# A change to a kernel

A Trainium2 kernel in Tile. Each change is traced through the code before it is run; then its result is given, and at the end why.

## The inputs

The reference program's inputs, by name, type and shape:

~~~text
x: float32 [128, 128, 256]
adj: int32 [128, 128, 128]
L0_gnn_W: float32 [256, 256]
L0_gnn_a_src: float32 [4, 64]
L0_gnn_a_dst: float32 [4, 64]
L1_gnn_weight: float32 [3, 256, 256]
L1_gnn_w_ih: float32 [768, 256]
L1_gnn_w_hh: float32 [768, 256]
L1_gnn_b_ih: float32 [768]
L1_gnn_b_hh: float32 [768]
L2_gnn_adj: float32 [1]
L2_gnn_weight: float32 [4, 256, 256]
L2_gnn_bias: float32 [256]
L3_gnn_W: float32 [256, 256]
L3_gnn_a: float32 [1, 512]
~~~

## The kernel

This version passes the check below.

~~~python
from contextlib import ExitStack
import concourse.bass as bass
import concourse.tile as tile
from concourse import mybir
from concourse.bass import ts
from concourse.masks import make_identity
from concourse._compat import with_exitstack
F32 = mybir.dt.float32
BF16 = mybir.dt.bfloat16
I32 = mybir.dt.int32
AF = mybir.ActivationFunctionType
ALU = mybir.AluOpType
AX = mybir.AxisListType
P = 128
N = 128
D = 256
C = D // P
H, F = 4, 64
L = 3
R = 4
Q = 32
G = 4
GATES, OTHERS = 4, 4
EPS = 1e-5
SLOPE = 0.2
NEG = -1e30
SEL = {"r": 0, "z": 1, "nh": 2, "ni": 2}
TERMS = {"r": {"h0", "h1", "a0", "a1"}, "z": {"h0", "h1", "a0", "a1"}, "nh": {"h0", "h1"}, "ni": {"a0", "a1"}}
AHEAD, BEHIND = 1, 1
STEPS = """
tttttttttttttttttttttttttttttttttttttttttttttttttttttttttttttttttttttttttttttttttttttttttttttttttttt
ttttttttttttttttttttlllhhhhhhhhhhhhhhhhhhhhhhhhhhhhhhhhhhhhhhhhhhhhhhhhhhhhhhhhhhhhhhhhhhhhhhhhhhhhh
hhhhhhhhhhhhhhhhhhhhhhhhhhhhhhhhhhhhhhhhhhhbbbbbbbbbbbbbbbbbbbbbbbbbbbbbbbbbbbbbbbbbbbbbbbbbbbbbbbbb
bbbbbbbbbbbbbbbbbbbbbbbbbbbbbbbbbbbbbbbbbbbbbbbbbbbbbbbbbbbbbbbbbbbbbbbbbbbbbbbbbbbbbbbbbbbbbbbbbbbb
bbbbbbbbbbbbbbbbbbbbbbbbbbbbbbbbbbbbbbbbbbbm
"""
LETTERS = {"b": ("b", 0), "h": ("h", 1), "l": ("l", 1), "m": ("l", 0), "t": ("t", -1)}
ORDER = [LETTERS[s] for s in STEPS if s in LETTERS]
@with_exitstack
def kernel_body(ctx: ExitStack, tc: tile.TileContext, a: dict, out: bass.AP):
    nc = tc.nc
    x, adj = a["x"], a["adj"]
    B = x.shape[0]
    NG = B // G
    cp = ctx.enter_context(tc.tile_pool(name="const", bufs=1))
    sp = ctx.enter_context(tc.tile_pool(name="work", bufs=1))
    dp = ctx.enter_context(tc.tile_pool(name="scratch", bufs=2, space=bass.MemoryType.DRAM))
    pp = ctx.enter_context(tc.tile_pool(name="psum", bufs=1, space=bass.MemoryType.PSUM))
    def bank(*shape, tag="ps"):
        t = pp.tile([P, 512], F32, tag=tag, name=tag, bufs=GATES if tag == "gate" else OTHERS)
        n = 1
        for s in shape:
            n *= s
        if len(shape) == 1:
            return t[:, :n]
        names = "abcd"[: len(shape)]
        sizes = {k: s for k, s in zip(names[1:], shape[1:])}
        return t[:, :n].rearrange(f"p ({' '.join(names)}) -> p {' '.join(names)}", **sizes)
    def matmul(ps, lhsT, rhs, start=True, stop=True):
        nc.tensor.matmul(ps, lhsT, rhs, start=start, stop=stop)
    def transpose(ps, src):
        nc.tensor.transpose(ps, src, ident)
    ident = cp.tile([P, P], F32, tag="ident", name="ident")
    make_identity(nc, ident)
    neghalf = cp.tile([P, G], F32, tag="neghalf", name="neghalf")
    nc.gpsimd.memset(neghalf, -0.5)
    negone = cp.tile([P, 1], F32, tag="negone", name="negone")
    nc.gpsimd.memset(negone, -1.0)
    unmet = cp.tile([P, NG], F32, tag="unmet", name="unmet")
    def squares(t, src):
        for b in range(P // Q):
            nc.sync.dma_start(
                t[ts(b, Q)].rearrange("r (i s) -> r i s", s=Q),
                src.rearrange("(i r) m -> r i m", r=Q)[:, :, ts(b, Q)],
            )
    def load_adj(st):
        st["adj"] = sp.tile([P, G, N], I32, tag="adj", name=f"adj_{st['g']}", bufs=5)
        nc.sync.dma_start(st["adj"], adj[st["graphs"]].rearrange("g n m -> n g m"))
    def load_rows(st):
        st["x0"] = sp.tile([P, G, D], F32, tag="x0", name=f"x0_{st['g']}")
        nc.sync.dma_start(st["x0"], x[st["graphs"]].rearrange("g n d -> n g d"))
    def load_x_squares(st):
        st["x0s"] = sp.tile([P, C, G * N], F32, tag="x0s", name=f"x0s_{st['g']}")
        for c in range(C):
            squares(st["x0s"][:, c, :], x[st["graphs"]].rearrange("g n d -> (g n) d")[:, ts(c, P)])
    def load_adj_squares(st):
        st["adj_s"] = sp.tile([P, G * N], I32, tag="adj_s", name=f"adj_s_{st['g']}")
        squares(st["adj_s"], adj[st["graphs"]].rearrange("g n m -> (g n) m"))
    def loads(st):
        for load in (load_x_squares, load_adj, load_rows, load_adj_squares):
            if st["g"] != 0 or load is load_adj_squares:
                load(st)
            yield
    def state(g):
        return {"g": g, "graphs": slice(g * G, (g + 1) * G), "relations": 1, "first": g == 0, "last": g == NG - 1}
    states = {0: state(0)}
    w0 = cp.tile([P, C, D + 2 * H], F32, tag="w0", name="w0")
    nc.sync.dma_start(w0[:, :, :D], a["L0_gnn_W"].rearrange("(c p) o -> p c o", p=P))
    vec = sp.tile([P, 4, D], F32, tag="y", name="vec", bufs=2)
    nc.sync.dma_start(vec[:, 0, :], a["L0_gnn_a_src"].rearrange("h f -> (h f)").partition_broadcast(P))
    nc.sync.dma_start(vec[:, 1, :], a["L0_gnn_a_dst"].rearrange("h f -> (h f)").partition_broadcast(P))
    load_x_squares(states[0])
    load_adj(states[0])
    w1 = []
    for l, tag in enumerate(("hr", "xb", "x3T")):
        w1.append(sp.tile([P, C, D], F32, tag=tag, name=f"w1_{l}"))
        nc.sync.dma_start(w1[l], a["L1_gnn_weight"][l].rearrange("(c p) o -> p c o", p=P))
    wih = []
    for e, tag in enumerate(("wh3", "x2")):
        wih.append(sp.tile([P, 3 * D], F32, tag=tag, name=f"wih_{e}"))
        nc.sync.dma_start(wih[e], a["L1_gnn_w_ih"][e * P : (e + 1) * P, :])
    load_rows(states[0])
    whh = cp.tile([P, C, 3 * D], F32, tag="whh", name="whh")
    nc.sync.dma_start(whh, a["L1_gnn_w_hh"].rearrange("(c p) o -> p c o", p=P))
    bih = cp.tile([P, 3 * C], F32, tag="bih", name="bih")
    nc.sync.dma_start(bih, a["L1_gnn_b_ih"])
    bhh = cp.tile([P, 3 * C], F32, tag="bhh", name="bhh")
    nc.sync.dma_start(bhh, a["L1_gnn_b_hh"])
    w3 = cp.tile([P, C, D + 2], F32, tag="w3", name="w3")
    nc.sync.dma_start(w3[:, :, :D], a["L3_gnn_W"].rearrange("(c p) o -> p c o", p=P))
    nc.sync.dma_start(vec[:, 2, :], a["L3_gnn_a"][0, :D].partition_broadcast(P))
    nc.sync.dma_start(vec[:, 3, :], a["L3_gnn_a"][0, D:].partition_broadcast(P))
    w2 = cp.tile([P, C, D], F32, tag="w2", name="w2")
    def load_w2(t, r):
        nc.sync.dma_start(t, a["L2_gnn_weight"][r].rearrange("(c p) o -> p c o", p=P))
        return t
    load_w2(w2, 0)
    b2 = cp.tile([P, D], F32, tag="b2", name="b2")
    nc.sync.dma_start(b2, a["L2_gnn_bias"].partition_broadcast(P))
    for i in range(4):
        for c in range(C):
            w, nh = (w0, H) if i < 2 else (w3, 1)
            prod = sp.tile([P, D], F32, tag="n", name=f"prod_{c}_{i}", bufs=2)
            nc.vector.tensor_mul(prod, w[:, c, :D], vec[:, i, :])
            lo = D + i % 2 * nh
            nc.vector.tensor_reduce(w[:, c, lo : lo + nh], prod.rearrange("p (h f) -> p h f", h=nh), AX.X, ALU.add)
    identb = cp.tile([P, P], BF16, tag="identb", name="identb")
    nc.vector.tensor_copy(identb, ident)
    picks = {}
    for S in (G * H, G):
        one = sp.tile([3 * S, S], F32, tag="pick", name=f"one_{S}", bufs=2)
        nc.vector.tensor_add(one, ident[: 3 * S, :S], ident[: 3 * S, S : 2 * S])
        nc.vector.tensor_add(one, one, ident[: 3 * S, 2 * S : 3 * S])
        picks[S] = cp.tile([3 * S, S, P], BF16, tag=f"pick{S}", name=f"pick_{S}")
        nc.vector.tensor_copy(picks[S], one.unsqueeze(2).to_broadcast([3 * S, S, P]))
    bhalf = cp.tile([P, 2 * C], F32, tag="bhalf", name="bhalf")
    nc.vector.tensor_add(bhalf, bih[:, : 2 * C], bhh[:, : 2 * C])
    nc.vector.tensor_scalar(bhalf, bhalf, 0.5, None, ALU.mult)
    bhn = cp.tile([P, C], F32, tag="bhn", name="bhn")
    nc.vector.tensor_scalar(bhn, bhh[:, 2 * C :], 0.5, None, ALU.mult)
    wc = cp.tile([P, L, C, 3 * D], F32, tag="wc", name="wc")
    def fold_weights():
        for l in range(L):
            w1T = sp.tile([P, C, D], F32, tag="agT", name=f"w1T_{l}", bufs=4)
            for e in range(C):
                ps = bank(C, P)
                for c in range(C):
                    transpose(ps[:, c, :], w1[l][:, c, ts(e, P)])
                nc.scalar.copy(w1T[:, e, :].rearrange("p (c d) -> p c d", c=C), ps)
            for c in range(C):
                for lo, hi in ((0, 512), (512, 3 * D)):
                    ps = bank(hi - lo)
                    for e in range(C):
                        matmul(ps, w1T[:, e, ts(c, P)], wih[e][:, lo:hi], start=e == 0, stop=e == C - 1)
                    nc.vector.tensor_copy(wc[:, l, c, lo:hi], ps)
    def to_dram(name, *parts):
        d = dp.tile([sum(part.shape[1] for part in parts) * P, P], F32, tag="turn", name=f"d_{name}", bufs=4)
        lo = 0
        for part in parts:
            hi = lo + part.shape[1] * P
            nc.sync.dma_start(d[lo:hi].rearrange("(k p) m -> p k m", p=P), part)
            lo = hi
        return d
    def from_dram(name, d):
        t = sp.tile([P, d.shape[0]], F32, tag="sq", name=f"sq_{name}", bufs=4)
        squares(t, d)
        return t
    def turn_rows(st, x, tag, name, bufs, by_pe):
        if by_pe:
            yield
            yield
            t = sp.tile([P, C, G * N], F32, tag=tag, name=name, bufs=bufs)
            for c in range(C):
                ps = bank(G, N)
                for g in range(G):
                    transpose(ps[:, g, :], x[:, g, ts(c, P)])
                nc.scalar.copy(t[:, c, :].rearrange("p (g n) -> p g n", g=G), ps)
        else:
            d = to_dram(name, *(x[:, :, ts(c, P)] for c in range(C)))
            yield
            s = from_dram(name, d)
            yield
            t = sp.tile([P, C, G * N], F32, tag=tag, name=name, bufs=bufs)
            nc.vector.transpose(t.rearrange("p c m -> p (c m)"), s)
        st[tag] = t
        yield
    def layernorm(y, st, name, bufs=1):
        g0 = st["g"]
        sums = sp.tile([P, G, 6], F32, tag="st", name=f"st_{name}_{g0}", bufs=2)
        mv = sp.tile([P, G, 2], F32, tag="mv", name=f"mv_{name}_{g0}", bufs=2)
        rs = sp.tile([P, G], F32, tag="rs", name=f"rs_{name}_{g0}", bufs=2)
        mr = sp.tile([P, G], F32, tag="mr", name=f"mr_{name}_{g0}", bufs=2)
        def half(k):
            for g in range(k, k + 2):
                nc.vector.bn_stats(sums[:, g, :], y[:, g, :])
        def rest():
            for g in range(G):
                nc.vector.bn_aggr(mv[:, g, :], sums[:, g, :])
            nc.vector.tensor_scalar(rs, mv[:, :, 1], EPS, None, ALU.add)
            nc.gpsimd.tensor_tensor(rs, rs, neghalf[:, :G], ALU.pow)
            yield
            nc.vector.scalar_tensor_tensor(mr, mv[:, :, 0], -1.0, rs, ALU.mult, ALU.mult)
            yield
            o = sp.tile([P, G, D], F32, tag=name, name=f"{name}_{g0}", bufs=bufs)
            for g in range(G):
                nc.scalar.activation(
                    o[:, g, :], y[:, g, :], AF.Identity, bias=mr[:, g : g + 1], scale=rs[:, g : g + 1]
                )
                if g % 2:
                    yield
            st[name] = o
        return half, rest
    def residual_elu_norm(y, xin, st, name, layer, bufs=1):
        g0 = st["g"]
        half, rest = layernorm(y, st, name, bufs)
        halves = [slice(k, k + 2) for k in range(0, G, 2)]
        ts_ = []
        for s in halves:
            t = sp.tile([P, 2, D], F32, tag="elu", name=f"elu_{layer}_{g0}_{s.start}", bufs=2)
            ts_.append(t)
            nc.vector.tensor_scalar(t, y[:, s], 0.0, None, ALU.min)
            yield
            nc.scalar.activation(t, t, AF.Exp)
            yield
        for s, t in zip(halves, ts_):
            nc.vector.scalar_tensor_tensor(t, y[:, s], 0.0, t, ALU.max, ALU.add)
            nc.vector.scalar_tensor_tensor(y[:, s], t, -1.0, xin[:, s], ALU.add, ALU.add)
            yield
            half(s.start)
            yield
        yield from rest()
    def softmax_unscaled(em, nm, den, cols):
        nc.vector.scalar_tensor_tensor(em, em, SLOPE, em, ALU.mult, ALU.max)
        nc.vector.tensor_reduce(nm[:, cols], em, AX.X, ALU.max, negate=True)
        yield
        for r, i in enumerate(range(cols.start, cols.stop)):
            nc.scalar.activation(
                em[:, r, :], em[:, r, :], AF.Exp, bias=nm[:, i : i + 1], accum_out=den[:, i : i + 1]
            )
            if r % 4 == 3:
                yield
    def as_rows(st, cols, name):
        h = cols.shape[2]
        t = sp.tile([P, 3, G, h], BF16, tag="split", name=f"split_{name}", bufs=2)
        r = sp.tile([P, G, h], F32, tag="rest", name=f"rest_{name}", bufs=2)
        nc.vector.tensor_copy(t[:, 0], cols)
        nc.vector.tensor_sub(r, cols, t[:, 0])
        nc.vector.tensor_copy(t[:, 1], r)
        nc.vector.tensor_sub(t[:, 2], r, t[:, 1])
        yield
        k = 3 * G * h
        ps = pp.tile([P, 1024], BF16, tag="ps", name="psb", bufs=OTHERS)[:k, :N]
        nc.tensor.transpose(ps, t.rearrange("p k g h -> p (k g h)"), identb)
        yield
        st["rows"] = sp.tile([k, N], BF16, tag="rows", name=f"rows_{name}", bufs=2)
        nc.scalar.copy(st["rows"], ps)
        yield
    def absent(adj_t, name):
        nbias = sp.tile([P, G, N], F32, tag="nbias", name=f"nbias_{name}", bufs=2)
        nc.vector.tensor_scalar(nbias, adj_t, 0.0, NEG, ALU.is_le, ALU.mult)
        return nbias
    def head(st):
        g0, adj_t = st["g"], st["adj"]
        by_pe = st["first"]
        xT = sp.tile([P, C, G * N], F32, tag="x0T", name=f"x0T_{g0}")
        nc.vector.transpose(xT.rearrange("p c m -> p (c m)"), st["x0s"].rearrange("p c m -> p (c m)"))
        yield
        nbias = absent(adj_t, f"0_{g0}")
        yield
        if st["relations"] < R:
            above = sp.tile([P, G, N], F32, tag="adj_T", name=f"above_{g0}")
            nc.scalar.activation(above, adj_t, AF.Relu, bias=negone, accum_out=unmet[:, g0 : g0 + 1])
        yield
        wh = sp.tile([P, G, D + 2 * H], F32, tag="wh0", name=f"wh0_{g0}")
        for g in range(G):
            ps = bank(D + 2 * H)
            for c in range(C):
                matmul(ps, xT[:, c, ts(g, N)], w0[:, c, :], start=c == 0, stop=c == C - 1)
            yield
            nc.scalar.copy(wh[:, g, :], ps)
            yield
        yield from as_rows(st, wh[:, :, D + H :], f"0_{g0}")
        rows = st["rows"]
        nm = sp.tile([P, G * H], F32, tag="nm", name=f"nm0_{g0}", bufs=2)
        den = sp.tile([P, G * H], F32, tag="den", name=f"den0_{g0}", bufs=2)
        ems = []
        for k in range(0, G, 2):
            em = sp.tile([P, 2, H, N], F32, tag="em", name=f"em0_{g0}_{k}", bufs=2)
            for g in range(k, k + 2):
                ps = bank(H, N)
                for h in range(H):
                    matmul(ps[:, h, :], picks[G * H][:, g * H + h, :], rows)
                yield
                for h in range(H):
                    nc.vector.scalar_tensor_tensor(
                        em[:, g - k, h, :], ps[:, h, :], wh[:, g, D + h : D + h + 1], nbias[:, g, :], ALU.add, ALU.add
                    )
                yield
            blocks = em.rearrange("p g h n -> p (g h) n")
            yield from softmax_unscaled(blocks, nm, den, slice(k * H, (k + 2) * H))
            ems.append(em if by_pe else to_dram(f"em0_{g0}_{k}", blocks))
            yield
        for i, k in enumerate(range(0, G, 2)):
            if not by_pe:
                ems[i] = from_dram(f"em0_{g0}_{k}", ems[i])
            yield
        y = sp.tile([P, G, D], F32, tag="y", name=f"y0_{g0}", bufs=2)
        nc.vector.reciprocal(den, den)
        yield
        for i, k in enumerate(range(0, G, 2)):
            aT = sp.tile([P, 2, H, N], F32, tag="aT", name=f"aT0_{g0}_{k}", bufs=2)
            if by_pe:
                for j in range(2):
                    ps = bank(H, N)
                    for h in range(H):
                        transpose(ps[:, h, :], ems[i][:, j, h, :])
                    nc.vector.tensor_copy(aT[:, j], ps)
            else:
                nc.vector.transpose(aT.rearrange("p g h n -> p (g h n)"), ems[i])
            yield
            cols = slice(k * H, (k + 2) * H)
            ps = bank(2, H, F)
            for j in range(2):
                for h in range(H):
                    matmul(ps[:, j, h, :], aT[:, j, h, :], wh[:, k + j, ts(h, F)])
            yield
            nc.vector.tensor_tensor(
                y[:, k : k + 2, :].rearrange("p g (h f) -> p (g h) f", h=H),
                ps.rearrange("p g h f -> p (g h) f"),
                den[:, cols].unsqueeze(2).to_broadcast([P, 2 * H, F]),
                ALU.mult,
            )
            yield
        yield from residual_elu_norm(y, st["x0"], st, "x1", "0", bufs=2)
        st["edge"] = sp.tile([P, G, N], F32, tag="edge", name=f"edge_{g0}", bufs=2)
        nc.vector.tensor_scalar(st["edge"], adj_t, 0.0, None, ALU.not_equal)
        yield
        yield from turn_rows(st, st["x1"], "hT", f"h0T_{g0}", 3, by_pe)
    def neighbours(src, edge, name, into, c):
        ps = bank(G, N)
        for g in range(G):
            matmul(ps[:, g, :], src[:, g, :], edge[:, g, :])
        yield
        into[c] = sp.tile([P, G * N], F32, tag="agT", name=name, bufs=4)
        nc.vector.tensor_copy(into[c], ps.rearrange("p g n -> p (g n)"))
        yield
    def body(st):
        g0, x1, edge, hT = st["g"], st["x1"], st["edge"], st["hT"]
        agT = {}
        for c in range(C):
            yield from neighbours(x1[:, :, ts(c, P)], edge, f"agT0{c}_{g0}", agT, c)
        turns = None
        for l in range(L):
            hn = sp.tile([P, C, G * N], F32, tag="hT", name=f"h{l + 1}T_{g0}", bufs=3)
            ag_next = {}
            def turn(c, hn=hn, into=ag_next, l=l):
                if l == L - 1:
                    return
                ps = bank(G, N)
                for g in range(G):
                    transpose(ps[:, g, :], hn[:, c, ts(g, N)])
                yield
                hN = sp.tile([P, G, N], F32, tag="hN", name=f"h{l + 1}N{c}_{g0}", bufs=2)
                nc.scalar.copy(hN, ps)
                yield
                yield from neighbours(hN, edge, f"agT{l + 1}{c}_{g0}", into, c)
            late = []
            for c in range(C):
                gate = {}
                n = sp.tile([P, G * N], F32, tag="n", name=f"n{l}{c}_{g0}", bufs=2)
                d = sp.tile([P, G * N], F32, tag="d", name=f"d{l}{c}_{g0}", bufs=2)
                def part(name, *terms, c=c, gate=gate, l=l, hT=hT, agT=agT):
                    fresh = name not in gate
                    if fresh:
                        gate[name] = bank(G * N, tag="gate"), {"h0", "h1", "a0", "a1"} & TERMS[name]
                    ps, left = gate[name]
                    for term in terms:
                        k = int(term[1])
                        w, v = (whh, hT[:, k, :]) if term[0] == "h" else (wc[:, l], agT[k])
                        left.remove(term)
                        matmul(ps, w[:, k, ts(SEL[name] * C + c, P)], v, start=fresh, stop=not left)
                        fresh = False
                def sigmoid(name, col, c=c, gate=gate, l=l):
                    t = sp.tile([P, G * N], F32, tag="rz", name=f"{name}{l}{c}_{g0}", bufs=3)
                    nc.scalar.activation(t, gate[name][0], AF.Tanh, bias=bhalf[:, col : col + 1], scale=0.5)
                    return t
                def new(c=c, gate=gate, n=n, sigmoid=sigmoid):
                    tr = sigmoid("r", c)
                    yield
                    nc.scalar.activation(n, gate["nh"][0], AF.Identity, bias=bhn[:, c : c + 1], scale=0.5)
                    yield
                    nc.vector.scalar_tensor_tensor(n, tr, 1.0, n, ALU.add, ALU.mult)
                    yield
                def new_rest(c=c, gate=gate, n=n, d=d, hT=hT):
                    nc.vector.tensor_add(n, n, gate["ni"][0])
                    yield
                    nc.scalar.activation(n, n, AF.Tanh, bias=bih[:, 2 * C + c : 2 * C + c + 1])
                    yield
                    nc.gpsimd.tensor_sub(d, hT[:, c, :], n)
                    yield
                def update(c=c, d=d, n=n, hn=hn, sigmoid=sigmoid):
                    tz = sigmoid("z", C + c)
                    yield
                    nc.vector.scalar_tensor_tensor(d, tz, 1.0, d, ALU.add, ALU.mult)
                    nc.vector.scalar_tensor_tensor(hn[:, c, :], d, 0.5, n, ALU.mult, ALU.add)
                    yield
                if c == 0 and l > 0:
                    part("r", "h0", "a0")
                    yield
                    part("nh", "h0")
                    part("ni", "a0")
                    yield
                    yield from late_update
                    part("z", "h0", "a0")
                    yield
                    turned = late_turn
                    next(turned)
                    yield
                    part("r", "h1")
                    part("nh", "h1")
                    yield
                    next(turned)
                    yield
                    part("z", "h1")
                    yield
                    next(turned)
                    yield
                    next(turned)
                    yield
                    part("r", "a1")
                    yield
                    yield from new()
                    part("ni", "a1")
                    yield
                    yield from new_rest()
                    part("z", "a1")
                    yield
                else:
                    part("r", "h0", "h1")
                    yield
                    if c > 0:
                        yield from late_update
                    part("r", "a0", "a1")
                    yield
                    turned = late_turn if c > 0 else iter(())
                    for _ in turned:
                        yield
                        break
                    part("nh", "h0", "h1")
                    yield
                    yield from new()
                    for _ in turned:
                        yield
                        break
                    part("ni", "a0", "a1")
                    yield
                    yield from new_rest()
                    yield from turned
                    part("z", "h0", "h1")
                    yield
                    part("z", "a0", "a1")
                    yield
                late_update, late_turn = update(), turn(c)
            hT, agT = hn, ag_next
        yield from late_update
        st["h"] = hT
    def tail(st):
        g0, x1, hT, adj_t, relations = st["g"], st["x1"], st["h"], st["adj"], st["relations"]
        y = sp.tile([P, G, D], F32, tag="y", name=f"y1_{g0}", bufs=2)
        for c in range(C):
            ps = bank(G, N)
            for g in range(G):
                transpose(ps[:, g, :], hT[:, c, ts(g, N)])
            yield
            nc.vector.tensor_add(y[:, :, ts(c, P)], ps, x1[:, :, ts(c, P)])
            yield
        half, rest = layernorm(y, st, "x2")
        for k in range(0, G, 2):
            half(k)
            yield
        yield from rest()
        x2 = st["x2"]
        xb = sp.tile([P, G, D], F32, tag="xb", name=f"xb_{g0}")
        for g in range(G):
            nc.gpsimd.tensor_add(xb[:, g, :], x2[:, g, :], b2)
        yield
        adj_T = sp.tile([P, G, N], I32, tag="adj_T", name=f"adj_T_{g0}")
        nc.vector.transpose(adj_T.rearrange("p g n -> p (g n)"), st["adj_s"])
        y = sp.tile([P, G, D], F32, tag="y", name=f"y2_{g0}", bufs=2)
        half, rest = layernorm(y, st, "x3", bufs=2)
        step = G // relations
        for k in range(0, G, step):
            rel = sp.tile([P, step, relations, N], F32, tag="rel", name=f"rel_{g0}_{k}")
            for r in range(relations):
                nc.vector.tensor_scalar(rel[:, :, r, :], adj_T[:, k : k + step, :], float(r + 1), None, ALU.is_equal)
            yield
            hr = sp.tile([P, C, step, relations, N], F32, tag="hr", name=f"hr_{g0}_{k}")
            for c in range(C):
                ps = bank(step, relations, N)
                for g in range(k, k + step):
                    matmul(ps[:, g - k], x2[:, g, ts(c, P)], rel[:, g - k])
                yield
                nc.scalar.copy(hr[:, c], ps)
                yield
            for pair in range(k, k + step, 2):
                graphs = range(pair, min(pair + 2, k + step))
                ps = bank(len(graphs), D)
                for i in graphs:
                    for r in range(relations):
                        w = w2 if r == 0 else load_w2(sp.tile([P, C, D], F32, tag="w2r", name=f"w2r_{r}_{i}"), r)
                        for c in range(C):
                            matmul(
                                ps[:, i - pair, :],
                                hr[:, c, i - k, r, :],
                                w[:, c, :],
                                start=r == 0 and c == 0,
                                stop=r == relations - 1 and c == C - 1,
                            )
                yield
                s = slice(graphs.start, graphs.stop)
                nc.vector.tensor_add(y[:, s, :], ps, xb[:, s, :])
                yield
        for k in range(0, G, 2):
            half(k)
            yield
        yield from rest()
        x3 = st["x3"]
        nbias = absent(adj_t, f"3_{g0}")
        yield
        yield from turn_rows(st, x3, "x3T", f"x3T_{g0}", 1, st["last"])
        xT = st["x3T"]
        wh = sp.tile([P, G, D + 2], F32, tag="wh3", name=f"wh3_{g0}")
        for g in range(G):
            ps = bank(D + 2)
            for c in range(C):
                matmul(ps, xT[:, c, ts(g, N)], w3[:, c, :], start=c == 0, stop=c == C - 1)
            yield
            nc.scalar.copy(wh[:, g, :], ps)
            yield
        yield from as_rows(st, wh[:, :, D + 1 :], f"3_{g0}")
        em = sp.tile([P, G, N], F32, tag="em3", name=f"em3_{g0}")
        nm = sp.tile([P, G], F32, tag="nm", name=f"nm3_{g0}", bufs=2)
        den = sp.tile([P, G], F32, tag="den", name=f"den3_{g0}", bufs=2)
        ps = bank(G, N)
        for g in range(G):
            matmul(ps[:, g, :], picks[G][:, g, :], st["rows"])
        yield
        for g in range(G):
            nc.vector.scalar_tensor_tensor(
                em[:, g, :], ps[:, g, :], wh[:, g, D : D + 1], nbias[:, g, :], ALU.add, ALU.add
            )
        yield
        yield from softmax_unscaled(em, nm, den, slice(0, G))
        nc.vector.reciprocal(den, den)
        yield
        aT = sp.tile([P, G, N], F32, tag="aT3", name=f"aT3_{g0}")
        ps = bank(G, N)
        for g in range(G):
            transpose(ps[:, g, :], em[:, g, :])
        yield
        nc.scalar.copy(aT, ps)
        yield
        y = sp.tile([P, G, D], F32, tag="y", name=f"y3_{g0}", bufs=2)
        for k in range(0, G, 2):
            ps = bank(2, D)
            for g in range(k, k + 2):
                matmul(ps[:, g - k, :], aT[:, g, :], wh[:, g, :D])
            yield
            nc.vector.tensor_tensor(
                y[:, k : k + 2, :], ps, den[:, k : k + 2].unsqueeze(2).to_broadcast([P, 2, D]), ALU.mult
            )
            yield
        yield from residual_elu_norm(y, x3, st, "o", "3")
        nc.sync.dma_start(out[st["graphs"]].rearrange("g n d -> n g d"), st["o"])
        yield
    running = {}
    def advance(which, g):
        if not 0 <= g < NG:
            return
        st = states.setdefault(g, state(g))
        if (which, g) not in running:
            running[which, g] = {"l": loads, "h": head, "b": body, "t": tail}[which](st)
        next(running[which, g], None)
    for p in range(-AHEAD, NG + BEHIND):
        if p == 0:
            fold_weights()
        for which, ahead in ORDER:
            advance(which, p + ahead)
    last = {}
    for i in nc.cur_bb.bb.instructions:
        if i.engine in last and i.opcode != "TilePoolBoundary":
            tc.add_manual_dep(
                i,
                last[i.engine].name,
                mybir.DependencyInfo(mybir.DependencyClass.NoSync, mybir.DependencyReason.DATA),
                reason="in the order written",
            )
        if i.opcode != "TilePoolBoundary":
            last[i.engine] = i
    total = sp.tile([P, 1], F32, tag="total", name="total")
    nc.vector.tensor_reduce(total, unmet, AX.X, ALU.add)
    ones = sp.tile([P, 1], F32, tag="ones", name="ones")
    nc.vector.memset(ones, 1.0)
    ps = bank(1)
    matmul(ps[:1, :], total, ones)
    again = sp.tile([1, 1], I32, tag="again", name="again")
    nc.vector.tensor_scalar(again, ps[:1, :], 0.0, None, ALU.is_gt)
    redo = nc.values_load(again[:1, :1], min_val=0, max_val=1)
    with tc.If(redo > 0):
        with tc.For_i(0, B, G) as first:
            graphs = bass.ds(first, G)
            st = {"g": "all", "graphs": graphs, "relations": R, "first": False, "last": False}
            for stage in (loads, head, body, tail):
                for _ in stage(st):
                    pass
_INS = [
    "x", "adj", "L0_gnn_W", "L0_gnn_a_src", "L0_gnn_a_dst", "L1_gnn_weight", "L1_gnn_w_ih", "L1_gnn_w_hh",
    "L1_gnn_b_ih", "L1_gnn_b_hh", "L2_gnn_weight", "L2_gnn_bias", "L3_gnn_W", "L3_gnn_a",
]
_OUT = ((128, 128, 256), "float32")
def kernel(**inputs):
    import numpy as _np
    import concourse.bacc as _bacc
    import concourse.tile as _tile
    from concourse import mybir as _mybir
    from concourse.bass_utils import run_bass_kernel_spmd as _run
    laid = {name: _np.asarray(inputs[name]) for name in _INS}
    for name in ("L1_gnn_w_ih", "L1_gnn_w_hh", "L3_gnn_W"):
        laid[name] = laid[name].T
    for name in ("L1_gnn_b_ih", "L1_gnn_b_hh"):
        laid[name] = laid[name].reshape(-1, P).T
    nc = _bacc.Bacc("TRN2", target_bir_lowering=False, num_devices=1)
    arrays, args = {}, {}
    for name in _INS:
        v = _np.ascontiguousarray(laid[name])
        arrays[f"in_{name}_dram"] = v
        args[name] = nc.dram_tensor(
            f"in_{name}_dram", v.shape, _mybir.dt.from_np(v.dtype), kind="ExternalInput"
        ).ap()
    shape, dtype = _OUT
    out = nc.dram_tensor("out_0_dram", shape, _mybir.dt.from_np(_np.dtype(dtype)), kind="ExternalOutput").ap()
    with _tile.TileContext(nc) as tc:
        kernel_body(tc, args, out)
    r = _run(nc, [arrays], core_ids=[0])
    return r.results[0]["out_0_dram"]
~~~

## The check

Each version is built for the chip and then run in the instruction-level simulator with its race detector on. The run must end, and the outputs must be finite and agree with the reference within bounds. A version can fail by a data race, a semaphore race, a deadlock, NaN or inf, wrong values, a read of memory that it has not written, or a refusal by the build. The simulator fills memory that was never written with NaN and refuses most reads of bytes that still belong to an earlier tile. Tile gives a tile its slot at its first write; tiles of one tag take their slots in the order in which the code first writes them, while other ready work may be reordered; a deadlock over slots is found when the kernel is built.

## Change 1, to the kernel above

~~~diff
--- before.py
+++ after.py
@@ -46,8 +46,12 @@
     sp = ctx.enter_context(tc.tile_pool(name="work", bufs=1))
     dp = ctx.enter_context(tc.tile_pool(name="scratch", bufs=2, space=bass.MemoryType.DRAM))
     pp = ctx.enter_context(tc.tile_pool(name="psum", bufs=1, space=bass.MemoryType.PSUM))
+    taken = {}
+    def ring(pool, shape, dtype, tag, name, bufs):
+        k = taken[tag] = (taken.get(tag, -1) + 1) % bufs
+        return pool.tile(shape, dtype, tag=f"{tag}_{k}", name=name, bufs=1)
     def bank(*shape, tag="ps"):
-        t = pp.tile([P, 512], F32, tag=tag, name=tag, bufs=GATES if tag == "gate" else OTHERS)
+        t = ring(pp, [P, 512], F32, tag, tag, GATES if tag == "gate" else OTHERS)
         n = 1
         for s in shape:
             n *= s
@@ -74,7 +78,7 @@
                 src.rearrange("(i r) m -> r i m", r=Q)[:, :, ts(b, Q)],
             )
     def load_adj(st):
-        st["adj"] = sp.tile([P, G, N], I32, tag="adj", name=f"adj_{st['g']}", bufs=5)
+        st["adj"] = ring(sp, [P, G, N], I32, "adj", f"adj_{st['g']}", 5)
         nc.sync.dma_start(st["adj"], adj[st["graphs"]].rearrange("g n m -> n g m"))
     def load_rows(st):
         st["x0"] = sp.tile([P, G, D], F32, tag="x0", name=f"x0_{st['g']}")
@@ -96,17 +100,17 @@
     states = {0: state(0)}
     w0 = cp.tile([P, C, D + 2 * H], F32, tag="w0", name="w0")
     nc.sync.dma_start(w0[:, :, :D], a["L0_gnn_W"].rearrange("(c p) o -> p c o", p=P))
-    vec = sp.tile([P, 4, D], F32, tag="y", name="vec", bufs=2)
+    vec = ring(sp, [P, 4, D], F32, "y", "vec", 2)
     nc.sync.dma_start(vec[:, 0, :], a["L0_gnn_a_src"].rearrange("h f -> (h f)").partition_broadcast(P))
     nc.sync.dma_start(vec[:, 1, :], a["L0_gnn_a_dst"].rearrange("h f -> (h f)").partition_broadcast(P))
     load_x_squares(states[0])
     load_adj(states[0])
     w1 = []
-    for l, tag in enumerate(("hr", "xb", "x3T")):
+    for l, tag in enumerate(("hr", "xb", "x3T_0")):
         w1.append(sp.tile([P, C, D], F32, tag=tag, name=f"w1_{l}"))
         nc.sync.dma_start(w1[l], a["L1_gnn_weight"][l].rearrange("(c p) o -> p c o", p=P))
     wih = []
-    for e, tag in enumerate(("wh3", "x2")):
+    for e, tag in enumerate(("wh3", "x2_0")):
         wih.append(sp.tile([P, 3 * D], F32, tag=tag, name=f"wih_{e}"))
         nc.sync.dma_start(wih[e], a["L1_gnn_w_ih"][e * P : (e + 1) * P, :])
     load_rows(states[0])
@@ -130,7 +134,7 @@
     for i in range(4):
         for c in range(C):
             w, nh = (w0, H) if i < 2 else (w3, 1)
-            prod = sp.tile([P, D], F32, tag="n", name=f"prod_{c}_{i}", bufs=2)
+            prod = ring(sp, [P, D], F32, "n", f"prod_{c}_{i}", 2)
             nc.vector.tensor_mul(prod, w[:, c, :D], vec[:, i, :])
             lo = D + i % 2 * nh
             nc.vector.tensor_reduce(w[:, c, lo : lo + nh], prod.rearrange("p (h f) -> p h f", h=nh), AX.X, ALU.add)
@@ -138,7 +142,7 @@
     nc.vector.tensor_copy(identb, ident)
     picks = {}
     for S in (G * H, G):
-        one = sp.tile([3 * S, S], F32, tag="pick", name=f"one_{S}", bufs=2)
+        one = ring(sp, [3 * S, S], F32, "pick", f"one_{S}", 2)
         nc.vector.tensor_add(one, ident[: 3 * S, :S], ident[: 3 * S, S : 2 * S])
         nc.vector.tensor_add(one, one, ident[: 3 * S, 2 * S : 3 * S])
         picks[S] = cp.tile([3 * S, S, P], BF16, tag=f"pick{S}", name=f"pick_{S}")
@@ -151,7 +155,7 @@
     wc = cp.tile([P, L, C, 3 * D], F32, tag="wc", name="wc")
     def fold_weights():
         for l in range(L):
-            w1T = sp.tile([P, C, D], F32, tag="agT", name=f"w1T_{l}", bufs=4)
+            w1T = ring(sp, [P, C, D], F32, "agT", f"w1T_{l}", 4)
             for e in range(C):
                 ps = bank(C, P)
                 for c in range(C):
@@ -164,7 +168,7 @@
                         matmul(ps, w1T[:, e, ts(c, P)], wih[e][:, lo:hi], start=e == 0, stop=e == C - 1)
                     nc.vector.tensor_copy(wc[:, l, c, lo:hi], ps)
     def to_dram(name, *parts):
-        d = dp.tile([sum(part.shape[1] for part in parts) * P, P], F32, tag="turn", name=f"d_{name}", bufs=4)
+        d = ring(dp, [sum(part.shape[1] for part in parts) * P, P], F32, "turn", f"d_{name}", 4)
         lo = 0
         for part in parts:
             hi = lo + part.shape[1] * P
@@ -172,14 +176,14 @@
             lo = hi
         return d
     def from_dram(name, d):
-        t = sp.tile([P, d.shape[0]], F32, tag="sq", name=f"sq_{name}", bufs=4)
+        t = ring(sp, [P, d.shape[0]], F32, "sq", f"sq_{name}", 4)
         squares(t, d)
         return t
     def turn_rows(st, x, tag, name, bufs, by_pe):
         if by_pe:
             yield
             yield
-            t = sp.tile([P, C, G * N], F32, tag=tag, name=name, bufs=bufs)
+            t = ring(sp, [P, C, G * N], F32, tag, name, bufs)
             for c in range(C):
                 ps = bank(G, N)
                 for g in range(G):
@@ -190,16 +194,16 @@
             yield
             s = from_dram(name, d)
             yield
-            t = sp.tile([P, C, G * N], F32, tag=tag, name=name, bufs=bufs)
+            t = ring(sp, [P, C, G * N], F32, tag, name, bufs)
             nc.vector.transpose(t.rearrange("p c m -> p (c m)"), s)
         st[tag] = t
         yield
     def layernorm(y, st, name, bufs=1):
         g0 = st["g"]
-        sums = sp.tile([P, G, 6], F32, tag="st", name=f"st_{name}_{g0}", bufs=2)
-        mv = sp.tile([P, G, 2], F32, tag="mv", name=f"mv_{name}_{g0}", bufs=2)
-        rs = sp.tile([P, G], F32, tag="rs", name=f"rs_{name}_{g0}", bufs=2)
-        mr = sp.tile([P, G], F32, tag="mr", name=f"mr_{name}_{g0}", bufs=2)
+        sums = ring(sp, [P, G, 6], F32, "st", f"st_{name}_{g0}", 2)
+        mv = ring(sp, [P, G, 2], F32, "mv", f"mv_{name}_{g0}", 2)
+        rs = ring(sp, [P, G], F32, "rs", f"rs_{name}_{g0}", 2)
+        mr = ring(sp, [P, G], F32, "mr", f"mr_{name}_{g0}", 2)
         def half(k):
             for g in range(k, k + 2):
                 nc.vector.bn_stats(sums[:, g, :], y[:, g, :])
@@ -211,7 +215,7 @@
             yield
             nc.vector.scalar_tensor_tensor(mr, mv[:, :, 0], -1.0, rs, ALU.mult, ALU.mult)
             yield
-            o = sp.tile([P, G, D], F32, tag=name, name=f"{name}_{g0}", bufs=bufs)
+            o = ring(sp, [P, G, D], F32, name, f"{name}_{g0}", bufs)
             for g in range(G):
                 nc.scalar.activation(
                     o[:, g, :], y[:, g, :], AF.Identity, bias=mr[:, g : g + 1], scale=rs[:, g : g + 1]
@@ -226,7 +230,7 @@
         halves = [slice(k, k + 2) for k in range(0, G, 2)]
         ts_ = []
         for s in halves:
-            t = sp.tile([P, 2, D], F32, tag="elu", name=f"elu_{layer}_{g0}_{s.start}", bufs=2)
+            t = ring(sp, [P, 2, D], F32, "elu", f"elu_{layer}_{g0}_{s.start}", 2)
             ts_.append(t)
             nc.vector.tensor_scalar(t, y[:, s], 0.0, None, ALU.min)
             yield
@@ -251,22 +255,22 @@
                 yield
     def as_rows(st, cols, name):
         h = cols.shape[2]
-        t = sp.tile([P, 3, G, h], BF16, tag="split", name=f"split_{name}", bufs=2)
-        r = sp.tile([P, G, h], F32, tag="rest", name=f"rest_{name}", bufs=2)
+        t = ring(sp, [P, 3, G, h], BF16, "split", f"split_{name}", 2)
+        r = ring(sp, [P, G, h], F32, "rest", f"rest_{name}", 2)
         nc.vector.tensor_copy(t[:, 0], cols)
         nc.vector.tensor_sub(r, cols, t[:, 0])
         nc.vector.tensor_copy(t[:, 1], r)
         nc.vector.tensor_sub(t[:, 2], r, t[:, 1])
         yield
         k = 3 * G * h
-        ps = pp.tile([P, 1024], BF16, tag="ps", name="psb", bufs=OTHERS)[:k, :N]
+        ps = ring(pp, [P, 1024], BF16, "ps", "psb", OTHERS)[:k, :N]
         nc.tensor.transpose(ps, t.rearrange("p k g h -> p (k g h)"), identb)
         yield
-        st["rows"] = sp.tile([k, N], BF16, tag="rows", name=f"rows_{name}", bufs=2)
+        st["rows"] = ring(sp, [k, N], BF16, "rows", f"rows_{name}", 2)
         nc.scalar.copy(st["rows"], ps)
         yield
     def absent(adj_t, name):
-        nbias = sp.tile([P, G, N], F32, tag="nbias", name=f"nbias_{name}", bufs=2)
+        nbias = ring(sp, [P, G, N], F32, "nbias", f"nbias_{name}", 2)
         nc.vector.tensor_scalar(nbias, adj_t, 0.0, NEG, ALU.is_le, ALU.mult)
         return nbias
     def head(st):
@@ -291,11 +295,11 @@
             yield
         yield from as_rows(st, wh[:, :, D + H :], f"0_{g0}")
         rows = st["rows"]
-        nm = sp.tile([P, G * H], F32, tag="nm", name=f"nm0_{g0}", bufs=2)
-        den = sp.tile([P, G * H], F32, tag="den", name=f"den0_{g0}", bufs=2)
+        nm = ring(sp, [P, G * H], F32, "nm", f"nm0_{g0}", 2)
+        den = ring(sp, [P, G * H], F32, "den", f"den0_{g0}", 2)
         ems = []
         for k in range(0, G, 2):
-            em = sp.tile([P, 2, H, N], F32, tag="em", name=f"em0_{g0}_{k}", bufs=2)
+            em = ring(sp, [P, 2, H, N], F32, "em", f"em0_{g0}_{k}", 2)
             for g in range(k, k + 2):
                 ps = bank(H, N)
                 for h in range(H):
@@ -314,11 +318,11 @@
             if not by_pe:
                 ems[i] = from_dram(f"em0_{g0}_{k}", ems[i])
             yield
-        y = sp.tile([P, G, D], F32, tag="y", name=f"y0_{g0}", bufs=2)
+        y = ring(sp, [P, G, D], F32, "y", f"y0_{g0}", 2)
         nc.vector.reciprocal(den, den)
         yield
         for i, k in enumerate(range(0, G, 2)):
-            aT = sp.tile([P, 2, H, N], F32, tag="aT", name=f"aT0_{g0}_{k}", bufs=2)
+            aT = ring(sp, [P, 2, H, N], F32, "aT", f"aT0_{g0}_{k}", 2)
             if by_pe:
                 for j in range(2):
                     ps = bank(H, N)
@@ -342,7 +346,7 @@
             )
             yield
         yield from residual_elu_norm(y, st["x0"], st, "x1", "0", bufs=2)
-        st["edge"] = sp.tile([P, G, N], F32, tag="edge", name=f"edge_{g0}", bufs=2)
+        st["edge"] = ring(sp, [P, G, N], F32, "edge", f"edge_{g0}", 2)
         nc.vector.tensor_scalar(st["edge"], adj_t, 0.0, None, ALU.not_equal)
         yield
         yield from turn_rows(st, st["x1"], "hT", f"h0T_{g0}", 3, by_pe)
@@ -351,7 +355,7 @@
         for g in range(G):
             matmul(ps[:, g, :], src[:, g, :], edge[:, g, :])
         yield
-        into[c] = sp.tile([P, G * N], F32, tag="agT", name=name, bufs=4)
+        into[c] = ring(sp, [P, G * N], F32, "agT", name, 4)
         nc.vector.tensor_copy(into[c], ps.rearrange("p g n -> p (g n)"))
         yield
     def body(st):
@@ -361,7 +365,7 @@
             yield from neighbours(x1[:, :, ts(c, P)], edge, f"agT0{c}_{g0}", agT, c)
         turns = None
         for l in range(L):
-            hn = sp.tile([P, C, G * N], F32, tag="hT", name=f"h{l + 1}T_{g0}", bufs=3)
+            hn = ring(sp, [P, C, G * N], F32, "hT", f"h{l + 1}T_{g0}", 3)
             ag_next = {}
             def turn(c, hn=hn, into=ag_next, l=l):
                 if l == L - 1:
@@ -370,15 +374,15 @@
                 for g in range(G):
                     transpose(ps[:, g, :], hn[:, c, ts(g, N)])
                 yield
-                hN = sp.tile([P, G, N], F32, tag="hN", name=f"h{l + 1}N{c}_{g0}", bufs=2)
+                hN = ring(sp, [P, G, N], F32, "hN", f"h{l + 1}N{c}_{g0}", 2)
                 nc.scalar.copy(hN, ps)
                 yield
                 yield from neighbours(hN, edge, f"agT{l + 1}{c}_{g0}", into, c)
             late = []
             for c in range(C):
                 gate = {}
-                n = sp.tile([P, G * N], F32, tag="n", name=f"n{l}{c}_{g0}", bufs=2)
-                d = sp.tile([P, G * N], F32, tag="d", name=f"d{l}{c}_{g0}", bufs=2)
+                n = ring(sp, [P, G * N], F32, "n", f"n{l}{c}_{g0}", 2)
+                d = ring(sp, [P, G * N], F32, "d", f"d{l}{c}_{g0}", 2)
                 def part(name, *terms, c=c, gate=gate, l=l, hT=hT, agT=agT):
                     fresh = name not in gate
                     if fresh:
@@ -391,7 +395,7 @@
                         matmul(ps, w[:, k, ts(SEL[name] * C + c, P)], v, start=fresh, stop=not left)
                         fresh = False
                 def sigmoid(name, col, c=c, gate=gate, l=l):
-                    t = sp.tile([P, G * N], F32, tag="rz", name=f"{name}{l}{c}_{g0}", bufs=3)
+                    t = ring(sp, [P, G * N], F32, "rz", f"{name}{l}{c}_{g0}", 3)
                     nc.scalar.activation(t, gate[name][0], AF.Tanh, bias=bhalf[:, col : col + 1], scale=0.5)
                     return t
                 def new(c=c, gate=gate, n=n, sigmoid=sigmoid):
@@ -472,11 +476,11 @@
                     yield
                 late_update, late_turn = update(), turn(c)
             hT, agT = hn, ag_next
+        st["h"] = hT
         yield from late_update
-        st["h"] = hT
     def tail(st):
         g0, x1, hT, adj_t, relations = st["g"], st["x1"], st["h"], st["adj"], st["relations"]
-        y = sp.tile([P, G, D], F32, tag="y", name=f"y1_{g0}", bufs=2)
+        y = ring(sp, [P, G, D], F32, "y", f"y1_{g0}", 2)
         for c in range(C):
             ps = bank(G, N)
             for g in range(G):
@@ -496,7 +500,7 @@
         yield
         adj_T = sp.tile([P, G, N], I32, tag="adj_T", name=f"adj_T_{g0}")
         nc.vector.transpose(adj_T.rearrange("p g n -> p (g n)"), st["adj_s"])
-        y = sp.tile([P, G, D], F32, tag="y", name=f"y2_{g0}", bufs=2)
+        y = ring(sp, [P, G, D], F32, "y", f"y2_{g0}", 2)
         half, rest = layernorm(y, st, "x3", bufs=2)
         step = G // relations
         for k in range(0, G, step):
@@ -549,8 +553,8 @@
             yield
         yield from as_rows(st, wh[:, :, D + 1 :], f"3_{g0}")
         em = sp.tile([P, G, N], F32, tag="em3", name=f"em3_{g0}")
-        nm = sp.tile([P, G], F32, tag="nm", name=f"nm3_{g0}", bufs=2)
-        den = sp.tile([P, G], F32, tag="den", name=f"den3_{g0}", bufs=2)
+        nm = ring(sp, [P, G], F32, "nm", f"nm3_{g0}", 2)
+        den = ring(sp, [P, G], F32, "den", f"den3_{g0}", 2)
         ps = bank(G, N)
         for g in range(G):
             matmul(ps[:, g, :], picks[G][:, g, :], st["rows"])
@@ -570,7 +574,7 @@
         yield
         nc.scalar.copy(aT, ps)
         yield
-        y = sp.tile([P, G, D], F32, tag="y", name=f"y3_{g0}", bufs=2)
+        y = ring(sp, [P, G, D], F32, "y", f"y3_{g0}", 2)
         for k in range(0, G, 2):
             ps = bank(2, D)
             for g in range(k, k + 2):
~~~

### Trace

1. The diff, in order.
- `ring` is added: a counter per tag; call j takes tag `{tag}_{j % bufs}` with `bufs=1`.
- `bank`: PSUM tags become `gate_0..3` and `ps_0..3`.
- `adj` (5), `vec` on `y` (2) go through `ring`.
- `w1_2` moves to tag `x3T_0`, `wih_1` to `x2_0`.
- `prod` (`n`, 2), `one` (`pick`, 2), `w1T` (`agT`, 4), DRAM `turn` (4), `sq` (4).
- `turn_rows`: `hT` (3), `x3T` (1).
- `layernorm`: `st`, `mv`, `rs`, `mr` (2), output `x1` (2), `x2` (1), `x3` (2), `o` (1); `elu` (2).
- `as_rows`: `split`, `rest`, `rows` (2), `psb` on `ps`; `nbias` (2).
- `head`: `nm`, `den`, `em`, `y`, `aT`, `edge` (2).
- `neighbours`: `agT` (4). `body`: `hn` on `hT` (3), `hN`, `n`, `d` (2), `rz` (3); `st["h"] = hT` moves above `yield from late_update`.
- `tail`: `y`, `nm`, `den` (2).
No shape, engine or operand changes.

2. What `ring` alters. Before, a tile took any free slot of its tag at its first write. Now the slot is fixed by call order, and in SBUF and PSUM tile j's first write waits until tile j − bufs is released by its last reader. For each SBUF or PSUM tag, tile j − bufs must therefore be freed before tile j's first write can run, whatever other slots are free.

3. Order of tracing. `STEPS` holds 120 `t`, 3 `l`, 120 `h`, 200 `b`, 1 `m`. Counting yields: `body` has 4 + 12 + 18 + 20 + 18 + 20 + 14 + 2 = 108, `head` about 55, `tail` about 65. Each stage runs whole within its letters. So trip p traces tail(p−1), three loads of p+1, head(p+1), body(p), then `load_adj_squares` of p. With `NG = 32`, p runs from −1 to 32. The `add_manual_dep` loop, `reason="in the order written"`, chains each engine's instructions in this order.

4. Space. PSUM: 4 `gate` + 4 `ps` tags, each `[P, 512]` F32 or `[P, 1024]` BF16, 2048 bytes: 8 banks as before. In SBUF each numbered tag is sized to the largest of a subset of the old tag's tiles, so nothing grows. The borrowed tags match: `ring(..., "x3T", ..., 1)` gives `x3T_0` and `layernorm(y, st, "x2")` gives `x2_0`. `w1_2` and `wih_1` are last read in `fold_weights` at p = 0, and tail(0) first writes those tags at p = 1. Closed.

5. The move of `st["h"] = hT`. Could tail read `hn` before the last `update`? tail(p) starts on trip p+1, and body(p) has finished its 108 yields within 200 `b` steps of trip p. The move changes no instruction order.

6. PSUM rings. `gate` per chunk: `r`→0, `nh`→1, `ni`→2, `z`→3, four calls each chunk, so names keep their slots. In the branch `c == 0 and l > 0`, the previous `z` is still live while `r`, `nh`, `ni` are taken; `yield from late_update` reads it in `sigmoid("z", C + c)` before `part("z", "h0", "a0")` rewrites `gate_3`. In the other branch `late_update` also precedes the new `z`. `ps`: in `turn`, the transposes' bank is copied by `nc.scalar.copy(hN, ps)` before `neighbours` takes the next one; elsewhere each bank is evacuated before the next call. First in, first out.

7. Tag `hT`, 3 slots, by hand.
- p = −1: head(0), `h0T_0` → `hT_0`.
- p = 0: head(1), `h0T_1` → `hT_1`. body(0): `h1T_0` → `hT_2`, `h2T_0` → `hT_0`, `h3T_0` → `hT_1`.
`h2T_0` replaces `h0T_0`, whose last readers are `nc.gpsimd.tensor_sub(d, hT[:, c, :], n)` and `part("z", "h0", "h1")` at l = 0, c = 1; its first write is in `update` of l = 1, c = 0, later in the trace. That one is sound.
Is `hT_1` free when `h3T_0` is first written? That write is `nc.vector.scalar_tensor_tensor(hn[:, c, :], d, 0.5, n, ALU.mult, ALU.add)` for l = 2, c = 0 of body(0). The holder `h0T_1` has been written by `nc.vector.transpose(t.rearrange(...), s)` and not read: its readers are in body(1), on trip 1, through `hT = st["hT"]`. The old code had `h1T_0`'s slot free at this point, since live tiles were `h0T_1` and `h2T_0` only. The ring names the wrong slot.

8. Can the wait be met by reordering? The release of `h0T_1` needs `part("r", "h0", "h1")` of body(1), TensorE matmuls on `hT[:, k, :]`. The manual chain places these after `transpose(ps[:, g, :], hT[:, c, ts(g, N)])` of tail(0), also TensorE, which reads `h3T_0`. So: write of `h3T_0` → release of `h0T_1` → body(1) matmuls → tail(0) transposes → write of `h3T_0`. A cycle.

9. The cycle does not depend on that chain alone. Tag `n`: eight `prod` tiles leave the counter at 1, so `n00_0`→0, `n01_0`→1, and every c = 0 tile takes `n_0`. `n20_0` is released only by the stalled `hn` write, which reads it. `n00_1` needs `n_0`, and `tensor_sub(d, hT[:, c, :], n)` of body(1), a reader of `h0T_1`, needs `n00_1`. The same loop closes through slots only. Trip 1 repeats the pattern: `h0T_2`→`hT_2`, `h1T_1`→0, `h2T_1`→1, `h3T_1`→2 on top of the unread `h0T_2`. Four calls per trip on three slots collide on every trip up to p = 30; only body(31) has no head before it.

10. Remaining tags that cross stages.
- `x1` (2): `x1_0`→0, `x1_1`→1, `x1_2`→0 in head(2), after tail(0) read `x1_0` on the same trip.
- `edge` (2): `edge_2`→0 on trip 1; `edge_0` died in body(0).
- `adj` (5): group g is live from trip g−1 to tail(g) on trip g+1, three at most.
- `y` (2): `vec`→0 is finished in the `prod` loop; `y0_0`→1, `y0_1`→0, then `y1_0`, `y2_0`, `y3_0` alternate, each dead within its stage.
- `agT` (4): `w1T`→0, 1, 2; `agT00`→3, `agT01`→0, `agT10`→1, `agT11`→2, `agT20`→3, `agT21`→0; each replaces a tile two layers old.
- `n`, `d` (2): `late_update` reads the other chunk's slot.
- `sq`, `turn` (4): at most two `ems` are pending; `em`, `aT`, `elu` take two per stage.
- `rz`, `hN`, `nm`, `den`, `rows`, `nbias`, `st`, `mv`, `rs`, `mr`, `x3`, `split`, `rest`, `pick`: consumed before the ring returns.
None of these adds a fault.

11. Weighing. Space holds and no operand changed, so a refusal for space or legality is not expected first. The one fault is `h3T_0` assigned to `hT_1` while `h0T_1` waits for body(1); it is certain on every schedule, by steps 8 and 9, and a deadlock over slots is found when the kernel is built. No data is overwritten, because the write waits rather than proceeds. The forecast is a deadlock reported by the build.

Verdict before the run: it deadlocks (chance of passing: 2 in 100).

### Result

The version deadlocked.

~~~text
DeadlockException: Deadlock detected!
Tile h3T_0_779 (needed by I-831, InstTensorScalarPtr from kernel.py::419) is waiting for a slot of tag 'hT_1' of pool 'work' (bufs=1); all of that tag's slots are held by h0T_1_607.
If the tiles on a line above must be live at the same time, raise bufs= for their tag or give some of them another tag.
  line 656, in kernel: with _tile.TileContext(nc) as tc:
~~~

## Trying a fix

Step 7 found this fault: `h3T_0_779` waits for the one slot of `hT_1` (`bufs=1`) that `h0T_1_607` holds, and step 8 closes the cycle. The repair tried here keeps fixed slots that spare the next group's unread `h0T`, without a fourth slot.

~~~diff
--- before.py
+++ after.py
@@ -197,5 +197,5 @@
             t = ring(sp, [P, C, G * N], F32, tag, name, bufs)
             nc.vector.transpose(t.rearrange("p c m -> p (c m)"), s)
-        st[tag] = t
+        st[tag], st[f"{tag}_slot"] = t, taken[tag]
         yield
     def layernorm(y, st, name, bufs=1):
@@ -350,5 +350,5 @@
         nc.vector.tensor_scalar(st["edge"], adj_t, 0.0, None, ALU.not_equal)
         yield
-        yield from turn_rows(st, st["x1"], "hT", f"h0T_{g0}", 3, by_pe)
+        yield from turn_rows(st, st["x1"], "hT", f"h0T_{g0}", 2, by_pe)
     def neighbours(src, edge, name, into, c):
         ps = bank(G, N)
@@ -366,5 +366,6 @@
         turns = None
         for l in range(L):
-            hn = ring(sp, [P, C, G * N], F32, "hT", f"h{l + 1}T_{g0}", 3)
+            k = st["hT_slot"] if l == 1 else 2
+            hn = sp.tile([P, C, G * N], F32, tag=f"hT_{k}", name=f"h{l + 1}T_{g0}", bufs=1)
             ag_next = {}
             def turn(c, hn=hn, into=ag_next, l=l):
~~~

`h0T` alternates between `hT_0` and `hT_1`; `h2T` reuses its own group's `h0T` slot, and `h1T` and `h3T` share `hT_2`. `h1T_1` waits only for tail(0), traced earlier, and `h0T_2` only for `h2T_0`, dead after body(0). Three slots of the old size remain, so space is unchanged. The remaining risk is a collision in another ring that the first deadlock hid; recounting `gate`, `agT`, `y`, `x1` and `rz` shows none. Chance of passing: 91 in 100.

The patched version passed the check.

The pass shows that the new slots close no cycle and that no other ring fails; the patched version was not run on a chip. It cures the fault, giving up the counter for `hn`; `h0T` keeps its counter, over two slots instead of three. "without a fourth slot" is a choice; no space total showed that a fourth would not fit. `if l == 1 else 2` does not serve an `L` above 3: with `L = 4` it would put `h4T` on `hT_2`, which `h3T` still holds for its readers.

## Why change 1 failed

The deciding rule comes from the code of `ring` and the check's text: a slot fixed by call order makes a tile's first write wait for that slot's holder, whatever else is free. Such a wait cannot end when a reader of the holder itself waits, through data, slots or an engine's chain, for that first write. In the first kernel `tag="hT"` with `bufs=3` protected these lines, because the tile could take the slot that `h1T_0` had freed.

On a chip. The build stops while the instructions are being ordered, so no program exists and nothing reaches a chip.

The trace in hindsight. Step 7 decided it, and it holds: numbering the `hT` calls by hand found the pair that the message names. The message does not choose between the TensorE chain of step 8 and the `n_0` path of step 9; both follow from the code. Step 10's "each replaces a tile two layers old" is false for the first group: `agT00_0` takes an unused slot, and `agT01_0`, `agT10_0` and `agT11_0` replace `w1T` tiles, which `fold_weights` has finished with, so no fault follows. Step 10's clearing of the other tags could not be tested while the build stopped at `hT_1`; the pass of the patched version, which keeps those rings, agrees with it.

To carry over. When a shared tag with `bufs=N` is replaced by a counter that fixes the slot by call order, number the calls in traced order across interleaved stages and check that tile j − N has its last reader before tile j's first write; where it has not, look for a path by which that reader waits for the write. Check first a tag that mixes a tile handed to the next trip with short-lived ones.
